# First full version of a hand-synchronised cross-attention plus MLP block: split-precision matmuls, spatial-bias softmax, and a second phase reusing the same SBUF

A Trainium2 kernel in raw Bass, reviewed for correctness before it was run.

## The reference

~~~python
import numpy as np
import jax
import jax.numpy as jnp
def _softmax(x, axis=-1):
    return jax.nn.softmax(x, axis=axis)
def _gelu(x):
    return jax.nn.gelu(x, approximate=True)
def _silu(x):
    return jax.nn.silu(x)
def _sigmoid(x):
    return jax.nn.sigmoid(x)
def _layernorm(x, axis=-1, eps=1e-05):
    m = jnp.mean(x, axis=axis, keepdims=True)
    v = jnp.var(x, axis=axis, keepdims=True)
    return (x - m) / jnp.sqrt(v + eps)
def _scatter_add(tgt, idx, src, axis=0):
    return tgt.at[idx].add(src)
def _segment_sum(src, seg, n):
    return jax.ops.segment_sum(src, seg, n)
kernel_name = 'mk_xattn_seq_d1_seqx_r2_432b35'
def setup_inputs(seed: int=0):
    np.random.seed(seed)
    _w = jnp.asarray
    def _rec_inputs():
        import jax
        import jax.numpy as jnp
        _rk = jax.random.key(seed)
        x = -0.0005207 + 1.001 * jax.random.normal(jax.random.fold_in(_rk, 1), (16, 256, 512), jnp.float32)
        _lenS = 256 - jax.random.randint(jax.random.fold_in(_rk, 7), (16,), 0, max(1, 256 // 4) + 1, jnp.int32)
        _lenS2 = 256 - jax.random.randint(jax.random.fold_in(_rk, 8), (16,), 0, max(1, 256 // 4) + 1, jnp.int32)
        _ctx_1024P = jax.random.normal(jax.random.fold_in(_rk, 11), (16, 16, 512), jnp.float32)
        _ctx_1024c = jax.random.dirichlet(jax.random.fold_in(_rk, 511), 0.3 * jnp.ones((16,), jnp.float32), (16, 256))
        _ctx_1024t = jnp.einsum('bsk,bkd->bsd', _ctx_1024c, _ctx_1024P)
        _ctx_1024t = _ctx_1024t * jax.lax.rsqrt(jnp.mean(jnp.square(_ctx_1024t)) + 1e-12) * 0.953939
        ctx_1024 = 4.13588e-05 + 0.999923 * (_ctx_1024t + 0.3 * jax.random.normal(jax.random.fold_in(_rk, 611), (16, 256, 512), jnp.float32))
        fside_BxSx2_0 = jax.random.uniform(jax.random.fold_in(_rk, 13), (16, 256, 2), jnp.float32, 0.0, 0.999707)
        fside_BxS2x2_0 = jax.random.uniform(jax.random.fold_in(_rk, 14), (16, 256, 2), jnp.float32, 0.0, 0.999884)
        _validS = jnp.arange(256)[None, :] < _lenS[:, None]
        _validS2 = jnp.arange(256)[None, :] < _lenS2[:, None]
        _causal = jnp.tril(jnp.ones((256, 256), dtype=bool))
        mask_BxS2_bf1 = jnp.ones((16, 256), dtype=bool)
        return (x, ctx_1024, fside_BxSx2_0, fside_BxS2x2_0, mask_BxS2_bf1)
    x, ctx_1024, fside_BxSx2_0, fside_BxS2x2_0, mask_BxS2_bf1 = _rec_inputs()
    def _L0_xattn_setup():
        import jax, jax.numpy as jnp
        import numpy as np
        LN_EPS = 1e-05
        def _ln(x, g, b):
            mu = jnp.mean(x, axis=-1, keepdims=True)
            var = jnp.var(x, axis=-1, keepdims=True)
            return (x - mu) * jax.lax.rsqrt(var + LN_EPS) * g + b
        key = jax.random.key(seed)
        ks = jax.random.split(key, 16)
        B, L, T, D, H = (4, 256, 1024, 512, 16)
        Dh = D * 4
        s = 0.02
        return {'queries': jax.random.normal(ks[0], (B, L, D), jnp.float32), 'tokens': jax.random.normal(ks[1], (B, T, D), jnp.float32), 'token_mask': jnp.ones((B, T), jnp.bool_), 'query_coords': jax.random.uniform(ks[2], (B, L, 2), jnp.float32), 'token_coords': jax.random.uniform(ks[3], (B, T, 2), jnp.float32), 'q_norm_g': jnp.ones((D,), jnp.float32), 'q_norm_b': jnp.zeros((D,), jnp.float32), 'kv_norm_g': jnp.ones((D,), jnp.float32), 'kv_norm_b': jnp.zeros((D,), jnp.float32), 'in_proj_w': jax.random.normal(ks[4], (3 * D, D), jnp.float32) * s, 'in_proj_b': jnp.zeros((3 * D,), jnp.float32), 'out_proj_w': jax.random.normal(ks[5], (D, D), jnp.float32) * s, 'out_proj_b': jnp.zeros((D,), jnp.float32), 'spatial_scale': jnp.ones((H,), jnp.float32), 'spatial_offset': jnp.zeros((H,), jnp.float32), 'mlp_norm_g': jnp.ones((D,), jnp.float32), 'mlp_norm_b': jnp.zeros((D,), jnp.float32), 'mlp_w1': jax.random.normal(ks[6], (Dh, D), jnp.float32) * s, 'mlp_b1': jnp.zeros((Dh,), jnp.float32), 'mlp_w2': jax.random.normal(ks[7], (D, Dh), jnp.float32) * s, 'mlp_b2': jnp.zeros((D,), jnp.float32)}
    _L0_xattn_all = _L0_xattn_setup()
    _L0_xattn_in = {k: v for k, v in _L0_xattn_all.items() if k in ('q_norm_g', 'q_norm_b', 'kv_norm_g', 'kv_norm_b', 'in_proj_w', 'in_proj_b', 'out_proj_w', 'out_proj_b', 'spatial_scale', 'spatial_offset', 'mlp_norm_g', 'mlp_norm_b', 'mlp_w1', 'mlp_b1', 'mlp_w2', 'mlp_b2')}
    del _L0_xattn_all
    return {'x': x, 'ctx_1024': ctx_1024, 'fside_BxSx2_0': fside_BxSx2_0, 'fside_BxS2x2_0': fside_BxS2x2_0, 'mask_BxS2_bf1': mask_BxS2_bf1, 'L0_xattn_q_norm_g': _L0_xattn_in['q_norm_g'], 'L0_xattn_q_norm_b': _L0_xattn_in['q_norm_b'], 'L0_xattn_kv_norm_g': _L0_xattn_in['kv_norm_g'], 'L0_xattn_kv_norm_b': _L0_xattn_in['kv_norm_b'], 'L0_xattn_in_proj_w': _L0_xattn_in['in_proj_w'], 'L0_xattn_in_proj_b': _L0_xattn_in['in_proj_b'], 'L0_xattn_out_proj_w': _L0_xattn_in['out_proj_w'], 'L0_xattn_out_proj_b': _L0_xattn_in['out_proj_b'], 'L0_xattn_spatial_scale': _L0_xattn_in['spatial_scale'], 'L0_xattn_spatial_offset': _L0_xattn_in['spatial_offset'], 'L0_xattn_mlp_norm_g': _L0_xattn_in['mlp_norm_g'], 'L0_xattn_mlp_norm_b': _L0_xattn_in['mlp_norm_b'], 'L0_xattn_mlp_w1': _L0_xattn_in['mlp_w1'], 'L0_xattn_mlp_b1': _L0_xattn_in['mlp_b1'], 'L0_xattn_mlp_w2': _L0_xattn_in['mlp_w2'], 'L0_xattn_mlp_b2': _L0_xattn_in['mlp_b2']}
def reference(x, ctx_1024, fside_BxSx2_0, fside_BxS2x2_0, mask_BxS2_bf1, L0_xattn_q_norm_g, L0_xattn_q_norm_b, L0_xattn_kv_norm_g, L0_xattn_kv_norm_b, L0_xattn_in_proj_w, L0_xattn_in_proj_b, L0_xattn_out_proj_w, L0_xattn_out_proj_b, L0_xattn_spatial_scale, L0_xattn_spatial_offset, L0_xattn_mlp_norm_g, L0_xattn_mlp_norm_b, L0_xattn_mlp_w1, L0_xattn_mlp_b1, L0_xattn_mlp_w2, L0_xattn_mlp_b2):
    import jax
    import jax.numpy as jnp
    def _L0_xattn_ref(queries, tokens, token_mask, query_coords, token_coords, q_norm_g, q_norm_b, kv_norm_g, kv_norm_b, in_proj_w, in_proj_b, out_proj_w, out_proj_b, spatial_scale, spatial_offset, mlp_norm_g, mlp_norm_b, mlp_w1, mlp_b1, mlp_w2, mlp_b2):
        import jax, jax.numpy as jnp
        import numpy as np
        LN_EPS = 1e-05
        def _ln(x, g, b):
            mu = jnp.mean(x, axis=-1, keepdims=True)
            var = jnp.var(x, axis=-1, keepdims=True)
            return (x - mu) * jax.lax.rsqrt(var + LN_EPS) * g + b
        B, L, D = queries.shape
        T = tokens.shape[1]
        H = spatial_scale.shape[0]
        hd = D // H
        q = _ln(queries, q_norm_g, q_norm_b)
        kv = _ln(tokens, kv_norm_g, kv_norm_b)
        qp = q @ in_proj_w[:D].T + in_proj_b[:D]
        kp = kv @ in_proj_w[D:2 * D].T + in_proj_b[D:2 * D]
        vp = kv @ in_proj_w[2 * D:].T + in_proj_b[2 * D:]
        qh = qp.reshape(B, L, H, hd).transpose(0, 2, 1, 3)
        kh = kp.reshape(B, T, H, hd).transpose(0, 2, 1, 3)
        vh = vp.reshape(B, T, H, hd).transpose(0, 2, 1, 3)
        scores = jnp.einsum('bhld,bhtd->bhlt', qh, kh) / np.sqrt(hd).astype(np.float32)
        diff = query_coords[:, :, None, :] - token_coords[:, None, :, :]
        dist = jnp.sqrt(jnp.maximum(jnp.sum(diff * diff, axis=-1), 0.0))
        bias = -spatial_scale[None, :, None, None] * dist[:, None] + spatial_offset[None, :, None, None]
        scores = scores + bias
        key_padding = ~token_mask
        scores = jnp.where(key_padding[:, None, None, :], -jnp.inf, scores)
        attn = jax.nn.softmax(scores, axis=-1)
        attn_out = jnp.einsum('bhlt,bhtd->bhld', attn, vh)
        attn_out = attn_out.transpose(0, 2, 1, 3).reshape(B, L, D)
        attn_out = attn_out @ out_proj_w.T + out_proj_b
        x = queries + attn_out
        h = _ln(x, mlp_norm_g, mlp_norm_b)
        h = jax.nn.gelu(h @ mlp_w1.T + mlp_b1, approximate=False)
        x = x + (h @ mlp_w2.T + mlp_b2)
        return x
    x = _L0_xattn_ref(x, ctx_1024, mask_BxS2_bf1, fside_BxSx2_0, fside_BxS2x2_0, L0_xattn_q_norm_g, L0_xattn_q_norm_b, L0_xattn_kv_norm_g, L0_xattn_kv_norm_b, L0_xattn_in_proj_w, L0_xattn_in_proj_b, L0_xattn_out_proj_w, L0_xattn_out_proj_b, L0_xattn_spatial_scale, L0_xattn_spatial_offset, L0_xattn_mlp_norm_g, L0_xattn_mlp_norm_b, L0_xattn_mlp_w1, L0_xattn_mlp_b1, L0_xattn_mlp_w2, L0_xattn_mlp_b2)
    return x
_drawn_inputs = setup_inputs
def setup_inputs(seed=0):
    import zlib
    import numpy as np
    out = dict(_drawn_inputs(seed))
    spreads = {'L0_xattn_q_norm_g': (1.0, 0.6),
     'L0_xattn_q_norm_b': (0.0, 2.0),
     'L0_xattn_kv_norm_g': (1.0, 0.6),
     'L0_xattn_kv_norm_b': (0.0, 0.42),
     'L0_xattn_in_proj_b': (0.0, 0.1),
     'L0_xattn_out_proj_b': (0.0, 0.1),
     'L0_xattn_spatial_scale': (1.0, 0.6),
     'L0_xattn_spatial_offset': (0.0, 2.0),
     'L0_xattn_mlp_norm_g': (1.0, 0.2),
     'L0_xattn_mlp_norm_b': (0.0, 0.348),
     'L0_xattn_mlp_b1': (0.0, 0.1),
     'L0_xattn_mlp_b2': (0.0, 0.1)}
    factors = {'fside_BxSx2_0': 8.0, 'fside_BxS2x2_0': 8.0}
    for name, (base, spread) in spreads.items():
        noise = np.random.default_rng([zlib.crc32(name.encode()), seed]).standard_normal(out[name].shape)
        drawn = base * np.exp(spread * noise) if base else spread * noise
        out[name] = jnp.asarray(drawn.astype(out[name].dtype))
    for name, factor in factors.items():
        out[name] = (out[name] * factor).astype(out[name].dtype)
    return out
~~~

## The kernel

A first version; none has passed the check yet.

The kernel computes the whole block in raw engine queues. Phase one does layer norm, QKV, spatially biased attention and the output projection, software-pipelined over 256 (batch, head) items; phase two runs the MLP over eight 512-token groups. Near-fp32 accuracy comes from high and low float32r parts in three passes, and from fp16 probabilities against three bf16 parts of V. Norm gains are folded into the weights and norm shifts into bias columns. Each dependency is a (semaphore, count) mark kept in `done` and waited on by the consumer's queue.

~~~python
from contextlib import ExitStack
import concourse.bass as bass
from concourse import mybir
F32 = mybir.dt.float32
F32R = mybir.dt.float32r
BF16 = mybir.dt.bfloat16
F16 = mybir.dt.float16
U8 = mybir.dt.uint8
ALU = mybir.AluOpType
ACT = mybir.ActivationFunctionType
P = 128
LN_EPS = 1e-05
P_SCALE = 2.0 ** 14
HI, LO = 0, 1
PASSES = ((HI, HI), (HI, LO), (LO, HI))
PV_PASSES = ((0, 0), (0, 1), (0, 2), (1, 0), (1, 1))
class Signal:
    def __init__(self, sem, step=1):
        self.sem, self.step, self.count = sem, step, 0
class Queue:
    def __init__(self):
        self.ops, self.seen = [], {}
    def wait(self, *marks):
        for mark in marks:
            if mark is None:
                continue
            signal, value = mark
            if self.seen.get(id(signal), 0) < value:
                self.seen[id(signal)] = value
                self.ops.append(lambda e, s=signal.sem, v=value: e.wait_ge(s, v))
    def do(self, make, signal=None):
        if signal is None:
            self.ops.append(make)
            return None
        signal.count += signal.step
        self.ops.append(lambda e, s=signal: make(e).then_inc(s.sem, s.step))
        return signal, signal.count
    def run(self, engine):
        for op in self.ops:
            op(engine)
def build_block(nc, x, ctx, tok_xy, q_xy, mask, w_qkv, w_o, w_1, w_2, cols, b_o, b_2, sp_scale, sp_offset, out, x1_dram):
    B, L, D = x.shape
    T = ctx.shape[1]
    H = sp_scale.shape[1]
    HD = D // H
    FF = w_1.shape[1]
    KT = D // P
    LC, TC = L // P, T // P
    HG, HPG = H // 4, 4
    MT = FF // P
    N_ITEMS = B * H
    GROUP_TOK = 512
    N_GROUPS = B * L // GROUP_TOK
    GT = GROUP_TOK // P
    SCORE_SCALE = float(HD) ** -0.5
    assert (L, T, D, HD, KT, HG) == (256, 256, 512, 32, 4, 4)
    es = ExitStack()
    with es:
        ARENA = 16512
        top = [ARENA]
        def sb(name, shape, dt, at=None):
            size = mybir.dt.size(dt)
            for s in shape[1:]:
                size *= s
            off = top[0] if at is None else at
            if at is None:
                top[0] += (size + 31) // 32 * 32
                assert top[0] <= 229344, (name, top[0])
            return nc.alloc_sbuf_tensor_at(name, shape, dt, offset=off)
        ident = sb("ident", [P, P], F32)
        cols_sb = sb("cols", [P, cols.shape[1]], F32)
        scale_neg = sb("scale_neg", [P, H], F32)
        offset_sb = sb("offset", [P, H], F32)
        q_neg = sb("q_neg", [P, B * LC * 2], F32)
        gq = sb("gq", [P, KT], F32)
        bias_qkv = sb("bias_qkv", [P, 12], F32)
        bias_1 = sb("bias_1", [P, MT], F32)
        neg_half = sb("neg_half", [P, 4], F32)
        stats = sb("stats", [P, 4, 6], F32)
        mean_var = sb("mean_var", [P, 4, 2], F32)
        var_eps = sb("var_eps", [P, 4], F32)
        rstd = sb("rstd", [P, 4], F32)
        phase1 = top[0]
        b_o_sb = sb("b_o", [P, D], F32)
        neg_max = sb("neg_max", [P, 4, LC], F32)
        row_sum = sb("row_sum", [P, 4, LC], F32)
        row_inv = sb("row_inv", [P, 4, LC], F32)
        w_qkv_sb = sb("w_qkv_sb", [P, 2, KT, 3 * D], F32R)
        w_o_sb = sb("w_o_sb", [P, 2, KT, D], F32R)
        xT = sb("xT", [P, 2, 2, 2, KT, L], F32R)
        stack = sb("stack", [P, 4, 2, HPG, L], F32R)
        qk_parts = sb("qk_parts", [P, 2, 2, L], F32R)
        v_parts = sb("v_parts", [P, 2, TC, 3, D], BF16)
        v_rest = sb("v_rest", [P, D], F32)
        attnT = sb("attnT", [P, 2, 2, HG, L], F32R)
        attn_y = sb("attn_y", [P, L], F32)
        raw = sb("raw", [P, 4, D], F32)
        x1_t = sb("x1_t", [P, 2, D], F32)
        dist = sb("dist", [P, 2, LC, T], F32)
        tok_rows = sb("tok_rows", [P, 2, T], F32)
        sq = sb("sq", [P, 2, LC, T], F32)
        mask_u8 = sb("mask_u8", [P, T], U8)
        mask_row = sb("mask_row", [P, T], F32)
        soft = sb("soft", [P, 4, LC, T], F32)
        PT_RING = 5
        pT = sb("pT", [P, PT_RING, 2, TC * L], F16)
        top[0] = phase1
        w_1_sb = sb("w_1_sb", [P, 2, KT, FF], F32R)
        w_2_sb = sb("w_2_sb", [P, 2, MT, D], F32R)
        hT = sb("hT", [P, 2, 2, KT, GROUP_TOK], F32R)
        hid = sb("hid", [P, 3, 2, GROUP_TOK], F32R)
        gelu = sb("gelu", [P, 2, GROUP_TOK], F32)
        x1_g = sb("x1_g", [P, 2, GT, D], F32)
        x1_n = sb("x1_n", [P, 2, D], F32)
        b_2_sb = sb("b_2", [P, D], F32)
        hT1_at = phase1 + 2 * 2 * 4 * KT * FF // 1 * 0
        w_stage = sb("w_stage", [P, 8, D], F32, at=phase1 + (2 * KT * FF + 2 * MT * D + 2 * KT * GROUP_TOK) * 4)
        def bank(name):
            return es.enter_context(nc.psum_tensor(name, [P, 512], F32))
        ps_s = [bank("ps_s0"), bank("ps_s1")]
        ps_pt = [bank("ps_pt0"), bank("ps_pt1")]
        ps_pv = bank("ps_pv")
        ps_tr = bank("ps_tr")
        ps_qk = bank("ps_qk")
        ps_vo = bank("ps_vo")
        def sig(name, step=1):
            return Signal(es.enter_context(nc.semaphore(name)), step)
        def dsig(name):
            return sig(name, 16)
        pe, act, dve, pool, sp = Queue(), Queue(), Queue(), Queue(), Queue()
        s_cols, s_small, s_bo = dsig("s_cols"), dsig("s_small"), dsig("s_bo")
        cols_in = sp.do(lambda e: e.dma_start(cols_sb[:], cols), s_cols)
        small_in = None
        for dst, src in ((scale_neg[:], sp_scale.to_broadcast([P, H])), (offset_sb[:], sp_offset.to_broadcast([P, H])),
                         (q_neg[:], q_xy)):
            small_in = sp.do(lambda e, d=dst, s=src: e.dma_start(d, s), s_small)
        G_Q, B_Q, G_KV, B_KV, B_IN, G_M, B_M, B_1 = 0, 4, 8, 12, 16, 28, 32, 36
        s_id, s_cst = sig("s_id"), sig("s_cst")
        pool.wait(pool.do(lambda e: e.memset(ident[:], 0.0), s_id))
        ident_done = pool.do(lambda e: e.affine_select(out=ident[:], in_=ident[:], compare_op=ALU.not_equal, fill=1.0,
                                                       base=0, pattern=[[-1, P]], channel_multiplier=1), s_id)
        pool.wait(ident_done)
        ones_done = pool.do(lambda e: e.memset(stack[96:97, :, 0, :, :].bitcast(F32), 1.0), s_id)
        pool.wait(ones_done)
        half_done = pool.do(lambda e: e.memset(neg_half[:], -0.5), s_id)
        dve.wait(cols_in, small_in)
        dve.do(lambda e: e.tensor_scalar(scale_neg[:], scale_neg[:], -1.0, None, ALU.mult), s_cst)
        gq_done = dve.do(lambda e: e.tensor_scalar(gq[:], cols_sb[:, G_Q:G_Q + KT], SCORE_SCALE, None, ALU.mult), s_cst)
        consts_done = dve.do(lambda e: e.tensor_scalar(q_neg[:], q_neg[:], -1.0, None, ALU.mult), s_cst)
        s_w = [dsig("s_w0"), dsig("s_w1")]
        s_w_hi, s_w_lo, s_bmm, s_bcol = sig("s_w_hi"), sig("s_w_lo"), sig("s_bmm"), sig("s_bcol")
        stages = (raw[:], soft[:].rearrange("p a b c -> p a (b c)"))
        w_lo_done = {}
        bmm_done = None
        def weight_parts(sec, k):
            if sec < 3:
                return [w_qkv_sb[:, part, k, sec * D:(sec + 1) * D] for part in (HI, LO)]
            return [w_o_sb[:, part, k, :] for part in (HI, LO)]
        for sec in range(4):
            stage = stages[sec % 2]
            src = w_o if sec == 3 else w_qkv[:, sec * D:(sec + 1) * D]
            sp.wait(w_lo_done.get(sec - 2), bmm_done if sec >= 2 else None)
            w_in = sp.do(lambda e, d=stage, s=src.rearrange("(k p) n -> p k n", p=P): e.dma_start(d, s), s_w[sec % 2])
            if sec < 3:
                b_ln = B_Q if sec == 0 else B_KV
                pe.wait(w_in, cols_in)
                for m in range(KT):
                    for k in range(KT):
                        mm = lambda e, m=m, k=k, sec=sec, st=stage, b=b_ln: e.matmul(
                            ps_tr[:, sec * KT + m:sec * KT + m + 1], st[:, k, m * P:(m + 1) * P],
                            cols_sb[:, b + k:b + k + 1], start=(k == 0), stop=(k == KT - 1))
                        last = pe.do(mm, s_bmm if (m, k) == (KT - 1, KT - 1) else None)
                bmm_done = last
            act.wait(w_in, gq_done)
            dve.wait(w_in)
            for k in range(KT):
                hi, lo = weight_parts(sec, k)
                g = {0: gq[:, k:k + 1], 3: 1.0}.get(sec, cols_sb[:, G_KV + k:G_KV + k + 1])
                hi_done = act.do(lambda e, o=hi, i=stage[:, k, :], g=g: e.activation(o, i, ACT.Copy, scale=g), s_w_hi)
                dve.wait(hi_done, gq_done)
                w_lo_done[sec] = dve.do(lambda e, o=lo, i=stage[:, k, :], g=g, h=hi: e.scalar_tensor_tensor(
                    out=o, in0=i, scalar=g, in1=h.bitcast(F32), op0=ALU.mult, op1=ALU.subtract), s_w_lo)
        stage_free = (w_lo_done[3], w_lo_done[2], bmm_done)
        bo_in = sp.do(lambda e: e.dma_start(b_o_sb[:], b_o.to_broadcast([P, D])), s_bo)
        dve.wait(bmm_done)
        dve.wait(dve.do(lambda e: e.tensor_tensor(bias_qkv[:], ps_tr[:, 0:12], cols_sb[:, B_IN:B_IN + 12], ALU.add), s_bcol))
        bcol_done = dve.do(lambda e: e.tensor_scalar(bias_qkv[:, 0:KT], bias_qkv[:, 0:KT], SCORE_SCALE, None, ALU.mult), s_bcol)
        s_raw = [dsig(f"s_raw{i}") for i in range(4)]
        s_st, s_ag, s_ve, s_rs, s_ap = sig("s_st"), sig("s_ag"), sig("s_ve"), sig("s_rs"), sig("s_ap")
        s_xtr, s_xhi, s_xlo = sig("s_xtr"), sig("s_xhi"), sig("s_xlo")
        s_qk, s_qkhi, s_qklo = sig("s_qk"), sig("s_qkhi"), sig("s_qklo")
        s_stack = [dsig(f"s_stack{i}") for i in range(4)]
        s_v, s_va, s_vr, s_vb, s_vr2, s_vc = [sig(n) for n in ("s_v", "s_va", "s_vr", "s_vb", "s_vr2", "s_vc")]
        s_xy, s_sq, s_d2, s_dist = dsig("s_xy"), sig("s_sq"), sig("s_d2"), sig("s_dist")
        s_mu, s_mrow = dsig("s_mu"), sig("s_mrow")
        s_bias, s_score, s_max, s_exp, s_inv, s_norm = [sig(n) for n in ("s_bias", "s_score", "s_max", "s_exp", "s_inv", "s_norm")]
        s_t, s_pthi, s_ptlo, s_pv, s_y, s_ahi, s_alo = [sig(n) for n in ("s_t", "s_pthi", "s_ptlo", "s_pv", "s_y", "s_ahi", "s_alo")]
        s_o, s_res, s_resb, s_x1 = sig("s_o"), [dsig("s_res0"), dsig("s_res1")], sig("s_resb"), sig("s_x1")
        s_x1st = [dsig("s_x1st0"), dsig("s_x1st1")]
        done = {}
        FIRST_USE = ("xlo_last", "qklo_last", "vo_free", "vc_last", "glo_last")
        def got(*key):
            if key not in done and (key[0] in FIRST_USE or any(i < 0 for i in key[1:])):
                return None
            return done[key]
        x_rows = x.rearrange("b (c p) d -> (b c) p d", p=P)
        c_rows = ctx.rearrange("b (c p) d -> (b c) p d", p=P)
        def load_inputs(b):
            for i in range(4):
                src = (x_rows if i < 2 else c_rows)[b * 2 + i % 2]
                sp.wait(got("xtr", b - 1, i), *(stage_free if b == 0 else ()))
                done["raw", b, i] = sp.do(lambda e, i=i, s=src: e.dma_start(raw[:, i, :], s), s_raw[i])
        def load_geometry(b):
            sp.wait(got("sq", b - 1))
            done["xy", b] = sp.do(lambda e, b=b: e.dma_start(
                tok_rows[:], tok_xy[b:b + 1].to_broadcast([P, 2, T])), s_xy)
            sp.wait(got("mrow_conv", b - 1))
            done["mask", b] = sp.do(lambda e, b=b: e.dma_start(mask_u8[96:97, :], mask[b:b + 1, :]), s_mu)
        def norm_stats(b, i):
            dve.wait(got("raw", b, i), got("ap", b - 1, 3))
            st = dve.do(lambda e, i=i: e.bn_stats(stats[:, i, :], raw[:, i, :]), s_st)
            dve.wait(st)
            done["ag", b] = dve.do(lambda e, i=i: e.bn_aggr(mean_var[:, i, :], stats[:, i, :]), s_ag)
        def norm_rstd(b):
            dve.wait(got("ag", b))
            ve = dve.do(lambda e: e.tensor_scalar(var_eps[:], mean_var[:, :, 1], LN_EPS, None, ALU.add), s_ve)
            pool.wait(ve, half_done)
            done["rstd", b] = pool.do(lambda e: e.tensor_tensor(rstd[:], var_eps[:], neg_half[:], ALU.pow), s_rs)
        def norm_apply(b, i):
            dve.wait(got("rstd", b))
            done["ap", b, i] = dve.do(lambda e, i=i: e.tensor_scalar(
                raw[:, i, :], raw[:, i, :], mean_var[:, i, 0:1], rstd[:, i:i + 1], ALU.subtract, ALU.mult), s_ap)
        def x_transpose(b, i):
            pe.wait(got("ap", b, i), got("xlo_last"), ident_done, bcol_done)
            for k in range(KT):
                tr = lambda e, i=i, k=k: e.transpose(ps_tr[:, k * P:(k + 1) * P], raw[:, i, k * P:(k + 1) * P], ident[:])
                last = pe.do(tr, s_xtr if k == KT - 1 else None)
            done["xtr", b, i] = last
        def x_parts(b, i):
            ring, which, tok = b % 2, i // 2, (i % 2) * P
            src = ps_tr[:].rearrange("p (k t) -> p k t", k=KT)
            hi = xT[:, ring, which, HI, :, tok:tok + P]
            lo = xT[:, ring, which, LO, :, tok:tok + P]
            act.wait(got("xtr", b, i), got("qk", 4 * (b - 2) + 3, 1), got("vproj", b - 2, 1))
            hi_done = act.do(lambda e, o=hi, s=src: e.activation(o, s, ACT.Copy), s_xhi)
            dve.wait(hi_done)
            done["xlo", b, i] = done["xlo_last",] = dve.do(lambda e, o=lo, s=src, h=hi: e.tensor_tensor(
                o, s, h.bitcast(F32), ALU.subtract), s_xlo)
        def qk_steps(G, which):
            b, hg = divmod(G, HG)
            ring = b % 2
            steps = []
            for k in range(KT):
                for wp, xp in PASSES:
                    first, last = (k, wp, xp) == (0, 0, 0), (k, wp, xp) == (KT - 1,) + PASSES[-1]
                    col = which * D + hg * P
                    mm = lambda e, k=k, wp=wp, xp=xp, f=first, l=last, c=col: e.matmul(
                        ps_qk[:, 0:L], w_qkv_sb[:, wp, k, c:c + P], xT[:, ring, which, xp, k, :], start=f, stop=l)
                    def step(mm=mm, f=first, l=last):
                        if f:
                            pe.wait(got("xlo", b, 2 * which + 1), got("qklo_last"), w_lo_done[which])
                        r = pe.do(mm, s_qk if l else None)
                        if l:
                            done["qk", G, which] = r
                    steps.append(step)
            return steps
        def qk_split(G, which):
            b, hg = divmod(G, HG)
            hi, lo = qk_parts[:, which, HI, :], qk_parts[:, which, LO, :]
            col = bias_qkv[:, which * KT + hg:which * KT + hg + 1]
            act.wait(got("qk", G, which), got("stack", G - 1), bcol_done)
            hi_done = act.do(lambda e, o=hi, c=col: e.activation(o, ps_qk[:, 0:L], ACT.Identity, bias=c), s_qkhi)
            dve.wait(hi_done)
            done["qklo", G, which] = done["qklo_last",] = dve.do(lambda e, o=lo, h=hi, c=col: e.scalar_tensor_tensor(
                out=o, in0=ps_qk[:, 0:L], scalar=c, in1=h.bitcast(F32), op0=ALU.add, op1=ALU.subtract), s_qklo)
        def stack_copies(G):
            b, hg = divmod(G, HG)
            slot = G % 4
            sp.wait(got("qklo", G, 0), got("qklo", G, 1), got("score", 4 * (G - 4) + 3), got("mrow", b), ones_done)
            for j in range(HPG):
                for r, (qp, kp) in enumerate(PASSES_QK):
                    base = qk_parts[32 * j:32 * j + 32, :, :, :].bitcast(F32).rearrange("p w s l -> p (w s) l")
                    src = base[:, qp:kp + 3:kp + 2 - qp, :]
                    dst = stack[32 * r:32 * r + 32, slot, :, j, :].bitcast(F32)
                    sp.do(lambda e, d=dst, s=src: e.dma_start(d, s), s_stack[slot])
            dst = stack[96:97, slot, 1, :, :].bitcast(F32)
            src = mask_row[96:97, :].rearrange("p (o t) -> p o t", o=1).to_broadcast([1, HPG, T])
            done["stack", G] = sp.do(lambda e, d=dst, s=src: e.dma_start(d, s), s_stack[slot])
        PASSES_QK = ((HI, HI), (HI, LO), (LO, HI))
        def mask_steps(b):
            row, src = mask_row[96:97, :], mask_u8[96:97, :]
            dve.wait(got("mask", b), got("stack", 4 * b - 1))
            m1 = dve.do(lambda e: e.tensor_scalar(row, src, 0.0, -3.0e38, ALU.is_equal, ALU.mult), s_mrow)
            done["mrow_conv", b] = m1
            dve.wait(m1)
            done["mrow", b] = dve.do(lambda e: e.tensor_scalar(row, row, 3.0e38, None, ALU.mult), s_mrow)
        def v_steps(b, tt):
            ring = b % 2
            steps = []
            for k in range(KT):
                for xp, wp in PASSES:
                    first, last = (k, xp, wp) == (0, 0, 0), (k, xp, wp) == (KT - 1,) + PASSES[-1]
                    mm = lambda e, k=k, wp=wp, xp=xp, f=first, l=last: e.matmul(
                        ps_vo[:], xT[:, ring, 1, xp, k, tt * P:(tt + 1) * P], w_qkv_sb[:, wp, k, 2 * D:3 * D], start=f, stop=l)
                    def step(mm=mm, f=first, l=last):
                        if f:
                            pe.wait(got("xlo", b, 3), got("vo_free"), w_lo_done[2])
                        r = pe.do(mm, s_v if l else None)
                        if l:
                            done["vproj", b, tt] = r
                    steps.append(step)
            return steps
        def v_split(b, tt):
            a, m, c = [v_parts[:, b % 2, tt, part, :] for part in range(3)]
            act.wait(got("vproj", b, tt), got("pv", 4 * (b - 2) + 3))
            va = act.do(lambda e: e.activation(a, ps_vo[:], ACT.Copy), s_va)
            dve.wait(va, got("vc_last"))
            r1 = done["vo_free",] = dve.do(lambda e: e.tensor_tensor(v_rest[:], ps_vo[:], a, ALU.subtract), s_vr)
            act.wait(r1)
            vb = act.do(lambda e: e.activation(m, v_rest[:], ACT.Copy), s_vb)
            pool.wait(r1, vb)
            done["v", b, tt] = done["vc_last",] = pool.do(lambda e: e.tensor_tensor(c, v_rest[:], m, ALU.subtract), s_vc)
        def dist_squares(b):
            act.wait(got("xy", b), consts_done, got("d2", b - 1))
            for c in range(2):
                for lc in range(LC):
                    col = (b * LC + lc) * 2 + c
                    done["sq", b] = act.do(lambda e, c=c, lc=lc, col=col: e.activation(
                        sq[:, c, lc, :], tok_rows[:, c, :], ACT.Square, bias=q_neg[:, col:col + 1]), s_sq)
        def dist_sum(b):
            dve.wait(got("sq", b), got("dist", b - 1))
            d2 = dve.do(lambda e: e.tensor_tensor(sq[:, 0, :, :], sq[:, 0, :, :], sq[:, 1, :, :], ALU.add), s_d2)
            dve.wait(d2)
            done["d2max", b] = dve.do(lambda e: e.tensor_scalar(sq[:, 0, :, :], sq[:, 0, :, :], 0.0, None, ALU.max), s_d2)
        def dist_sqrt(b):
            act.wait(got("d2max", b), got("bias", H * (b - 1) - 1))
            done["dist", b] = done["d2", b] = act.do(lambda e, b=b: e.activation(
                dist[:, b % 2, :, :], sq[:, 0, :, :], ACT.Sqrt), s_dist)
        def bias_tile(i):
            b, h = divmod(i, H)
            pool.wait(got("dist", b), got("t", i - 4), consts_done, *(stage_free if i < 4 else ()))
            done["bias", i] = pool.do(lambda e: e.tensor_scalar(
                soft[:, i % 4, :, :], dist[:, b % 2, :, :], scale_neg[:, h:h + 1], offset_sb[:, h:h + 1], ALU.mult, ALU.add), s_bias)
        def scores(i):
            b, h = divmod(i, H)
            slot, j = (i // 4) % 4, i % 4
            pe.wait(got("stack", i // 4), got("max", i - 2))
            for lc in range(LC):
                mm = lambda e, lc=lc: e.matmul(ps_s[i % 2][:, lc * T:(lc + 1) * T], stack[0:97, slot, 0, j, lc * P:(lc + 1) * P],
                                               stack[0:97, slot, 1, j, :], start=True, stop=True)
                r = pe.do(mm, s_score if lc == LC - 1 else None)
            done["score", i] = r
        def score_max(i):
            dve.wait(got("score", i), got("bias", i), got("exp", i - 4))
            for lc in range(LC):
                done["max", i] = done["max", i, lc] = dve.do(lambda e, lc=lc: e.tensor_tensor_reduce(
                    soft[:, i % 4, lc, :], ps_s[i % 2][:, lc * T:(lc + 1) * T], soft[:, i % 4, lc, :], -1.0, 3.0e38,
                    ALU.add, ALU.min, neg_max[:, i % 4, lc:lc + 1]), s_max)
        def exps(i):
            act.wait(got("inv", i - 4))
            for lc in range(LC):
                act.wait(got("max", i, lc))
                done["exp", i] = act.do(lambda e, lc=lc: e.activation(
                    soft[:, i % 4, lc, :], soft[:, i % 4, lc, :], ACT.Exp, scale=-1.0, bias=neg_max[:, i % 4, lc:lc + 1],
                    accum_out=row_sum[:, i % 4, lc:lc + 1]), s_exp)
        def inverse(i):
            dve.wait(got("exp", i), got("norm", i - 4))
            done["inv", i] = dve.do(lambda e: e.reciprocal(row_inv[:, i % 4, :], row_sum[:, i % 4, :]), s_inv)
        def normalise(i):
            pool.wait(got("inv", i))
            for lc in range(LC):
                done["norm", i] = pool.do(lambda e, lc=lc: e.tensor_scalar(
                    soft[:, i % 4, lc, :], soft[:, i % 4, lc, :], row_inv[:, i % 4, lc:lc + 1], P_SCALE, ALU.mult, ALU.mult), s_norm)
        def p_transpose(i):
            pe.wait(got("norm", i), got("ptlo", i - 2))
            for tc in range(TC):
                for lc in range(LC):
                    tr = lambda e, tc=tc, lc=lc: e.transpose(
                        ps_pt[i % 2][:, tc * L + lc * P:tc * L + (lc + 1) * P], soft[:, i % 4, lc, tc * P:(tc + 1) * P], ident[:])
                    r = pe.do(tr, s_t if (tc, lc) == (TC - 1, LC - 1) else None)
            done["t", i] = r
        def p_parts(i):
            hi, lo = pT[:, i % PT_RING, 0, :], pT[:, i % PT_RING, 1, :]
            act.wait(got("t", i), got("pv", (i - PT_RING) // 4) if i >= PT_RING else None)
            hi_done = act.do(lambda e: e.activation(hi, ps_pt[i % 2][:], ACT.Copy), s_pthi)
            dve.wait(hi_done)
            done["ptlo", i] = dve.do(lambda e: e.tensor_tensor(lo, ps_pt[i % 2][:], hi, ALU.subtract), s_ptlo)
        def attend(G):
            b, hg = divmod(G, HG)
            pe.wait(got("ptlo", 4 * G + 3), got("v", b, 1), got("y", G - 1))
            n = 0
            for tc in range(TC):
                for pp, vp in PV_PASSES:
                    for j in range(HPG):
                        h = hg * HPG + j
                        mm = lambda e, tc=tc, pp=pp, vp=vp, j=j, h=h, n=n: e.matmul(
                            ps_pv[32 * j:32 * j + 32, 0:L], v_parts[:, b % 2, tc, vp, h * HD:(h + 1) * HD],
                            pT[:, (4 * G + j) % PT_RING, pp, tc * L:(tc + 1) * L],
                            start=(n == 0), stop=(n == TC * len(PV_PASSES) - 1))
                        r = pe.do(mm, s_pv if (n, j) == (TC * len(PV_PASSES) - 1, HPG - 1) else None)
                    n += 1
            done["pv", G] = r
        def attn_parts(G):
            b, hg = divmod(G, HG)
            hi, lo = attnT[:, b % 2, HI, hg, :], attnT[:, b % 2, LO, hg, :]
            dve.wait(got("pv", G), got("alo", G - 1), bcol_done)
            y = done["y", G] = dve.do(lambda e: e.tensor_scalar(
                attn_y[:], ps_pv[:, 0:L], 1.0 / P_SCALE, bias_qkv[:, 2 * KT + hg:2 * KT + hg + 1], ALU.mult, ALU.add), s_y)
            act.wait(y, got("oproj", b - 2, 1))
            hi_done = act.do(lambda e: e.activation(hi, attn_y[:], ACT.Copy), s_ahi)
            pool.wait(hi_done)
            done["alo", G] = pool.do(lambda e: e.tensor_tensor(lo, attn_y[:], hi.bitcast(F32), ALU.subtract), s_alo)
        def o_steps(b, tt):
            steps = []
            for k in range(KT):
                for ap_, wp in PASSES:
                    first, last = (k, ap_, wp) == (0, 0, 0), (k, ap_, wp) == (KT - 1,) + PASSES[-1]
                    mm = lambda e, k=k, wp=wp, ap_=ap_, f=first, l=last: e.matmul(
                        ps_vo[:], attnT[:, b % 2, ap_, k, tt * P:(tt + 1) * P], w_o_sb[:, wp, k, :], start=f, stop=l)
                    def step(mm=mm, f=first, l=last):
                        if f:
                            pe.wait(got("alo", 4 * b + 3), got("vo_free"), w_lo_done[3])
                        r = pe.do(mm, s_o if l else None)
                        if l:
                            done["oproj", b, tt] = r
                    steps.append(step)
            return steps
        def load_residual(b, tt):
            sp.wait(got("x1st", b - 1, tt))
            r = sp.do(lambda e: e.dma_start(x1_t[:, tt, :], x_rows[b * 2 + tt]), s_res[tt])
            pool.wait(r, bo_in)
            done["res", b, tt] = pool.do(lambda e: e.tensor_tensor(x1_t[:, tt, :], x1_t[:, tt, :], b_o_sb[:], ALU.add), s_resb)
        def add_residual(b, tt):
            dve.wait(got("oproj", b, tt), got("res", b, tt))
            r = done["vo_free",] = dve.do(lambda e: e.tensor_tensor(x1_t[:, tt, :], ps_vo[:], x1_t[:, tt, :], ALU.add), s_x1)
            sp.wait(r)
            done["x1st", b, tt] = sp.do(lambda e: e.dma_start(x1_dram[b * 2 + tt], x1_t[:, tt, :]), s_x1st[tt])
        load_inputs(0)
        load_geometry(0)
        for i in range(4):
            norm_stats(0, i)
        norm_rstd(0)
        for i in range(4):
            norm_apply(0, i)
            x_transpose(0, i)
            x_parts(0, i)
        dist_squares(0)
        dist_sum(0)
        dist_sqrt(0)
        mask_steps(0)
        load_inputs(1)
        load_geometry(1)
        for G in range(3):
            for which in range(2):
                for step in qk_steps(G, which):
                    step()
                qk_split(G, which)
            stack_copies(G)
        bias_tile(0)
        for tt in range(TC):
            for step in v_steps(0, tt):
                step()
            v_split(0, tt)
        for i in range(4):
            norm_stats(1, i)
        norm_rstd(1)
        for i in range(4):
            norm_apply(1, i)
        fill_vo, fill_qk = [], []
        for n in range(N_ITEMS + 10):
            b, h = divmod(n, H)
            G, j = divmod(n, 4)
            if h in (4, 7) and 0 < b <= B:
                fill_vo += o_steps(b - 1, (h - 4) // 3)
            if h in (10, 13) and b + 1 < B:
                fill_vo += v_steps(b + 1, (h - 10) // 3)
            if j in (0, 2) and G + 3 < B * HG:
                fill_qk += qk_steps(G + 3, j // 2)
            if n < N_ITEMS:
                scores(n)
                score_max(n)
                exps(n)
            for step in fill_vo[:4]:
                step()
            fill_vo = fill_vo[4:]
            if 0 <= n - 2 < N_ITEMS:
                p_transpose(n - 2)
            if j == 2 and G >= 1 and G - 1 < B * HG:
                attend(G - 1)
            if h in (6, 9) and 0 < b <= B:
                add_residual(b - 1, (h - 6) // 3)
            if 0 <= n - 2 < N_ITEMS:
                p_parts(n - 2)
            if n < N_ITEMS:
                inverse(n)
            if 0 <= n - 1 < N_ITEMS:
                normalise(n - 1)
            if n + 1 < N_ITEMS:
                bias_tile(n + 1)
            if j == 2 and G >= 1 and G - 1 < B * HG:
                attn_parts(G - 1)
            if h in (12, 15) and b + 1 < B:
                v_split(b + 1, (h - 12) // 3)
            for step in fill_qk[:6]:
                step()
            fill_qk = fill_qk[6:]
            if h < 4 and b + 1 < B:
                x_transpose(b + 1, h)
                x_parts(b + 1, h)
            if j in (1, 3) and G + 3 < B * HG:
                qk_split(G + 3, j // 2)
                if j == 3:
                    stack_copies(G + 3)
            if h == 0 and b < B:
                for tt in range(LC):
                    load_residual(b, tt) if b == 0 else None
            if h == 10 and 0 < b < B:
                for tt in range(LC):
                    load_residual(b, tt)
            if h == 4 and b + 1 < B:
                mask_steps(b + 1)
            if h == 4 and b + 2 < B:
                load_inputs(b + 2)
            if 6 <= h < 10 and b + 2 < B:
                norm_stats(b + 2, h - 6)
            if h == 10 and b + 2 < B:
                norm_rstd(b + 2)
            if 11 <= h < 15 and b + 2 < B:
                norm_apply(b + 2, h - 11)
            if b + 1 < B:
                if h == 5:
                    dist_squares(b + 1)
                if h == 6:
                    dist_sum(b + 1)
                if h == 8:
                    dist_sqrt(b + 1)
                if h == 9 and b + 2 < B:
                    load_geometry(b + 2)
        phase1_end = (got("oproj", B - 1, 1), got("x1st", B - 1, 0), got("x1st", B - 1, 1), got("vo_free"))
        s_w1 = [dsig(f"s_w1_{i}") for i in range(4)]
        s_w2 = [dsig(f"s_w2_{i}") for i in range(4)]
        s_b2 = dsig("s_b2")
        s_w1hi, s_w1lo, s_w2hi, s_w2lo, s_b1m, s_b1 = [sig(n) for n in ("s_w1hi", "s_w1lo", "s_w2hi", "s_w2lo", "s_b1m", "s_b1")]
        s_g = [dsig(f"s_g{i}") for i in range(8)]
        s_gst, s_gag, s_gve, s_grs, s_gap = [sig(n) for n in ("s_gst", "s_gag", "s_gve", "s_grs", "s_gap")]
        s_gtr, s_ghi, s_glo = sig("s_gtr"), sig("s_ghi"), sig("s_glo")
        s_m1, s_gelu, s_hhi, s_hlo, s_m2, s_xb, s_out = [sig(n) for n in ("s_m1", "s_gelu", "s_hhi", "s_hlo", "s_m2", "s_xb", "s_out")]
        s_st2 = [dsig(f"s_st2_{i}") for i in range(8)]
        ps_acc = [ps_s[0], ps_s[1], ps_pt[0], ps_pt[1]]
        ps_m1 = [ps_pv, ps_qk]
        ps_b1 = ps_vo
        out_rows = out.rearrange("b (c p) d -> (b c) p d", p=P)
        for q in (sp, act, dve, pool, pe):
            q.wait(*phase1_end)
        b2_in = sp.do(lambda e: e.dma_start(b_2_sb[:], b_2.to_broadcast([P, D])), s_b2)
        def load_weights(m):
            r = m % 4
            sp.wait(got("w1lo", m - 4), got("b1m", m - 4), got("w2lo", m - 4))
            done["w1in", m] = sp.do(lambda e: e.dma_start(
                w_stage[:, r, :].rearrange("p (k n) -> p k n", k=KT),
                w_1[:, m * P:(m + 1) * P].rearrange("(k p) n -> p k n", p=P)), s_w1[r])
            done["w2in", m] = sp.do(lambda e: e.dma_start(w_stage[:, 4 + r, :], w_2[m * P:(m + 1) * P, :]), s_w2[r])
        def weight_tile(m):
            r = m % 4
            pe.wait(got("w1in", m), got("b1", m - 1))
            for k in range(KT):
                mm = lambda e, k=k: e.matmul(ps_b1[:, m:m + 1], w_stage[:, r, k * P:(k + 1) * P],
                                             cols_sb[:, B_M + k:B_M + k + 1], start=(k == 0), stop=(k == KT - 1))
                done["b1m", m] = pe.do(mm, s_b1m if k == KT - 1 else None)
            act.wait(got("w1in", m), got("w2in", m))
            for k in range(KT):
                hi = w_1_sb[:, HI, k, m * P:(m + 1) * P]
                hid_ = act.do(lambda e, k=k, o=hi: e.activation(o, w_stage[:, r, k * P:(k + 1) * P], ACT.Copy,
                                                                scale=cols_sb[:, G_M + k:G_M + k + 1]), s_w1hi)
                dve.wait(hid_)
                done["w1lo", m] = dve.do(lambda e, k=k, h=hi: e.scalar_tensor_tensor(
                    out=w_1_sb[:, LO, k, m * P:(m + 1) * P], in0=w_stage[:, r, k * P:(k + 1) * P],
                    scalar=cols_sb[:, G_M + k:G_M + k + 1], in1=h.bitcast(F32), op0=ALU.mult, op1=ALU.subtract), s_w1lo)
            w2hi = act.do(lambda e: e.activation(w_2_sb[:, HI, m, :], w_stage[:, 4 + r, :], ACT.Copy), s_w2hi)
            dve.wait(got("b1m", m))
            done["b1", m] = dve.do(lambda e: e.tensor_tensor(bias_1[:, m:m + 1], ps_b1[:, m:m + 1],
                                                             cols_sb[:, B_1 + m:B_1 + m + 1], ALU.add), s_b1)
            pool.wait(w2hi)
            done["w2lo", m] = pool.do(lambda e: e.tensor_tensor(w_2_sb[:, LO, m, :], w_stage[:, 4 + r, :],
                                                                w_2_sb[:, HI, m, :].bitcast(F32), ALU.subtract), s_w2lo)
        def g_load(g):
            for i in range(GT):
                sp.wait(got("gst", g - 2, i), *[got("x1st", 2 * g + 1, tt) for tt in range(2)])
                done["gin", g, i] = sp.do(lambda e, i=i: e.dma_start(x1_g[:, g % 2, i, :], x1_dram[g * GT + i]), s_g[g % 2 * 4 + i])
        def g_stats(g, i):
            dve.wait(got("gin", g, i), got("gap", g - 1, GT - 1))
            st = dve.do(lambda e: e.bn_stats(stats[:, i, :], x1_g[:, g % 2, i, :]), s_gst)
            dve.wait(st)
            done["gag", g] = dve.do(lambda e: e.bn_aggr(mean_var[:, i, :], stats[:, i, :]), s_gag)
        def g_rstd(g):
            dve.wait(got("gag", g))
            ve = dve.do(lambda e: e.tensor_scalar(var_eps[:], mean_var[:, :, 1], LN_EPS, None, ALU.add), s_gve)
            pool.wait(ve)
            done["grs", g] = pool.do(lambda e: e.tensor_tensor(rstd[:], var_eps[:], neg_half[:], ALU.pow), s_grs)
        def g_apply(g, i):
            prev = (g, i - 2) if i >= 2 else (g - 1, i + 2)
            dve.wait(got("grs", g), got("gtr", *prev))
            done["gap", g, i] = dve.do(lambda e: e.tensor_scalar(
                x1_n[:, i % 2, :], x1_g[:, g % 2, i, :], mean_var[:, i, 0:1], rstd[:, i:i + 1], ALU.subtract, ALU.mult), s_gap)
            pool.wait(got("gap", g, i), b2_in)
            done["xb", g, i] = pool.do(lambda e: e.tensor_tensor(x1_g[:, g % 2, i, :], x1_g[:, g % 2, i, :], b_2_sb[:], ALU.add), s_xb)
        def g_transpose(g, i):
            pe.wait(got("gap", g, i), got("glo_last"))
            for k in range(KT):
                tr = lambda e, k=k: e.transpose(ps_tr[:, k * P:(k + 1) * P], x1_n[:, i % 2, k * P:(k + 1) * P], ident[:])
                done["gtr", g, i] = pe.do(tr, s_gtr if k == KT - 1 else None)
            src = ps_tr[:].rearrange("p (k t) -> p k t", k=KT)
            hi, lo = [hT[:, g % 2, part, :, i * P:(i + 1) * P] for part in (HI, LO)]
            act.wait(got("gtr", g, i), got("m1", (g - 2) * MT + MT - 1),
                     *((got("w2lo", MT - 1), got("w1lo", MT - 1), got("b1m", MT - 1)) if g == 1 else ()))
            hi_done = act.do(lambda e: e.activation(hi, src, ACT.Copy), s_ghi)
            dve.wait(hi_done)
            done["glo", g, i] = done["glo_last",] = dve.do(lambda e: e.tensor_tensor(lo, src, hi.bitcast(F32), ALU.subtract), s_glo)
        def mlp_up(s):
            g, m = divmod(s, MT)
            pe.wait(got("glo", g, GT - 1), got("w1lo", m), got("gelu", s - 2))
            for k in range(KT):
                for wp, xp in PASSES:
                    first, last = (k, wp, xp) == (0, 0, 0), (k, wp, xp) == (KT - 1,) + PASSES[-1]
                    mm = lambda e, k=k, wp=wp, xp=xp, f=first, l=last: e.matmul(
                        ps_m1[s % 2][:], w_1_sb[:, wp, k, m * P:(m + 1) * P], hT[:, g % 2, xp, k, :], start=f, stop=l)
                    done["m1", s] = pe.do(mm, s_m1 if last else None)
            act.wait(got("m1", s), got("b1", m), got("hlo", s - 2))
            ge = done["gelu", s] = act.do(lambda e: e.activation(gelu[:, s % 2, :], ps_m1[s % 2][:], ACT.Gelu,
                                                                 bias=bias_1[:, m:m + 1]), s_gelu)
            act.wait(ge, got("m2", s - 3))
            hh = act.do(lambda e: e.activation(hid[:, s % 3, HI, :], gelu[:, s % 2, :], ACT.Copy), s_hhi)
            dve.wait(hh)
            done["hlo", s] = dve.do(lambda e: e.tensor_tensor(hid[:, s % 3, LO, :], gelu[:, s % 2, :],
                                                              hid[:, s % 3, HI, :].bitcast(F32), ALU.subtract), s_hlo)
        def mlp_down(s):
            g, m = divmod(s, MT)
            pe.wait(got("hlo", s), got("w2lo", m))
            for i in range(GT):
                if m == 0:
                    pe.wait(got("out", g - 1, i))
                for hp, wp in PASSES:
                    mm = lambda e, i=i, hp=hp, wp=wp: e.matmul(
                        ps_acc[i][:], hid[:, s % 3, hp, i * P:(i + 1) * P], w_2_sb[:, wp, m, :],
                        start=(m == 0 and (hp, wp) == PASSES[0]), stop=(m == MT - 1 and (hp, wp) == PASSES[-1]))
                    done["m2", s] = pe.do(mm, s_m2 if (hp, wp) == PASSES[-1] else None)
                if m == MT - 1:
                    dve.wait(got("m2", s), got("xb", g, i))
                    done["out", g, i] = dve.do(lambda e, i=i: e.tensor_tensor(
                        x1_g[:, g % 2, i, :], ps_acc[i][:], x1_g[:, g % 2, i, :], ALU.add), s_out)
                    sp.wait(got("out", g, i))
                    done["gst", g, i] = sp.do(lambda e, i=i: e.dma_start(out_rows[g * GT + i], x1_g[:, g % 2, i, :]), s_st2[g % 2 * 4 + i])
        g_load(0)
        for m in range(4):
            load_weights(m)
        for i in range(GT):
            g_stats(0, i)
        g_rstd(0)
        for i in range(GT):
            g_apply(0, i)
            g_transpose(0, i)
        for m in range(2):
            weight_tile(m)
            load_weights(m + 4)
        for s in range(N_GROUPS * MT + 1):
            g, m = divmod(s, MT)
            if s < N_GROUPS * MT:
                mlp_up(s)
            if g == 0:
                for w in (2 * m + 2, 2 * m + 3):
                    if w < MT:
                        weight_tile(w)
                    if w + 4 < MT:
                        load_weights(w + 4)
            if s >= 1:
                mlp_down(s - 1)
            if g + 1 < N_GROUPS:
                if m == 2:
                    g_load(g + 1)
                if 4 <= m < 8:
                    g_stats(g + 1, m - 4)
                if m == 8:
                    g_rstd(g + 1)
                if m in (9, 10):
                    g_apply(g + 1, m - 9)
                if 11 <= m < 15:
                    g_transpose(g + 1, m - 11)
                    if m < 13:
                        g_apply(g + 1, m - 9)
        for i in range(GT):
            for g in (N_GROUPS - 2, N_GROUPS - 1):
                sp.wait(got("gst", g, i))
        block = es.enter_context(nc.Block())
        block.sync(lambda e: sp.run(e))
        block.scalar(lambda e: act.run(e))
        block.vector(lambda e: dve.run(e))
        block.gpsimd(lambda e: pool.run(e))
        block.tensor(lambda e: pe.run(e))
def kernel(**inputs):
    import numpy as np
    import concourse.bacc as bacc
    from concourse.bass_utils import run_bass_kernel_spmd
    a = {k.replace("L0_xattn_", ""): np.asarray(v) for k, v in inputs.items()}
    x = a["x"]
    B, L, D = x.shape
    def columns(v):
        return v.reshape(-1, P).T
    lay = {
        "x": x,
        "ctx": a["ctx_1024"],
        "tok_xy": a["fside_BxS2x2_0"].transpose(0, 2, 1),
        "q_xy": a["fside_BxSx2_0"].reshape(-1, P, 2).transpose(1, 0, 2).reshape(P, -1),
        "mask": a["mask_BxS2_bf1"].view(np.uint8),
        "w_qkv": a["in_proj_w"].T,
        "w_o": a["out_proj_w"].T,
        "w_1": a["mlp_w1"].T,
        "w_2": a["mlp_w2"].T,
        "cols": np.concatenate([columns(a[n]) for n in (
            "q_norm_g", "q_norm_b", "kv_norm_g", "kv_norm_b", "in_proj_b", "mlp_norm_g", "mlp_norm_b", "mlp_b1")], axis=1),
        "b_o": a["out_proj_b"].reshape(1, -1),
        "b_2": a["mlp_b2"].reshape(1, -1),
        "sp_scale": a["spatial_scale"].reshape(1, -1),
        "sp_offset": a["spatial_offset"].reshape(1, -1),
    }
    nc = bacc.Bacc("TRN2", target_bir_lowering=False, num_devices=1)
    arrays, aps = {}, []
    for name, v in lay.items():
        arrays[f"in_{name}"] = np.ascontiguousarray(v)
        aps.append(nc.dram_tensor(f"in_{name}", v.shape, mybir.dt.from_np(v.dtype), kind="ExternalInput").ap())
    out = nc.dram_tensor("out_0", x.shape, F32, kind="ExternalOutput").ap()
    x1 = nc.dram_tensor("x1_scratch", (B * L // P, P, D), F32).ap()
    build_block(nc, *aps, out, x1)
    return run_bass_kernel_spmd(nc, [arrays], core_ids=[0]).results[0]["out_0"]
~~~

## The check

The check is the build for the chip, then a run in the instruction-level simulator with its race detector on. The run must end, and the outputs must be finite and agree with the reference within bounds. The ways it can end:

A. it passes
B. a data race: two accesses to the same memory (SBUF, PSUM or DRAM) that nothing orders, a PSUM bank conflict among them
C. a semaphore race: a wait that different increments can meet, or an increment or clear that is not ordered with a wait and can change what the wait sees
D. deadlock or hang: instructions wait on each other for ever, whether the build finds the cycle, the simulator stops, or the run times out
E. NaN or inf turns up in an output or on the way
F. wrong values: finite, but they differ from the reference by more than the check allows
G. a read of memory that was never written or still holds another tile's data, or an access out of bounds
H. the build refuses the kernel: no space, an operand or instruction that the hardware rules do not allow, or a check of the builder such as low-precision accumulation
I. the chip stops the program with an error

## The review, before the run

**Deadlock and counts.** `got` returns a recorded mark, returns None for a negative index or a first use, and otherwise raises KeyError. Every wait therefore names an increment appended earlier, so program order is a valid schedule and no cycle can form. The late lookups resolve:
- `p_parts(i)` needs `pv` of group `(i-5)//4`. At n=4G+2 that is G-2, and at n=4G+3 it is G-1, attended one trip before.
- `qk_steps` queues 12 steps and runs 6 per trip, so `qk_split` at j=1 and j=3 finds its mark.
- `fill_vo` runs 4 per trip: 4–6, 7–9, 10–12, 13–15. The tail to n=265 finishes `add_residual(15, 1)`.

**Semaphores.** Each compute semaphore has one incrementing engine. `s_stack[slot]` takes 13 DMAs (208), and every wait is for the full total. The next round on a slot waits for `score` of group G-4, which itself waited for that total. The other DMA semaphores have one transfer in flight, except `s_small`, which is awaited at its total of 48.

**SBUF.** Phase one ends at 229312, under the asserted 229344. Phase two ends at 220768. `w_stage` lies at 165472–181856, exactly `hT[:, 1]`. The g==1 wait on `w2lo`, `w1lo` and `b1m` of tile 15 covers its readers. `phase1_end` is awaited by all five queues and covers the last PE, DVE and store work, with ACT and Pool covered through `alo`.

**`mask_row`.** The rewrite waits only for stack 4b+3, while the DMA of stack 4b+2 uses another semaphore. The order still exists: `qk_split(4b+3, 0)` has ACT wait `got("stack", G - 1)`, and DVE then waits `hi_done`.

**Rings.**
- `soft` has four slots; its refill waits `t(i-4)`.
- `pT` has five slots: four for the group being attended and one for the next item.
- `qk_parts` waits for the previous stack's DMAs.
- `v_rest` waits `vc_last`.
- `xT`, `attnT`, `v_parts` and `dist` wait for their last reader two batches back.
- `hid`, `gelu`, `x1_n` and `x1_g` are likewise covered.

**PSUM.** All eight banks are used. Wherever ACT and DVE both read a bank, DVE waits for ACT's mark and PE waits for DVE's. The four open groups in `ps_pv` lie in different 32-partition quadrants; the Trainium skill's PSUM page says first-matmul clearing is per bank and quadrant, so they do not disturb each other. The 12 bias columns in `ps_tr` are finished one group at a time. The `ps_acc` banks hold one group each across 16 trips.

**Same-engine read after write.** The code waits on its own marks at `bn_stats` to `bn_aggr`, the distance sum and max, the two mask steps, gelu to `hid`, and the `bias_qkv` pair.

**Layouts and numerics.** `base[:, qp:kp+3:kp+2-qp, :]` selects rows (0,2), (0,3), (1,2), the three intended products. Row 96 multiplies 1.0 by a mask value of -0.0. `tensor_tensor_reduce` gives -(s+bias) and its minimum, so `Exp` with scale -1 and that bias is at most 1. Probabilities times 2^14 stay within fp16. V's bias is added after normalisation, which is valid because rows sum to one. Gelu is the exact form in both the reference and the kernel.

**Least trusted.** `stack` is a float32r matmul operand, yet it is filled by DMAs and a memset through `.bitcast(F32)`. The values are already rounded by ACT and DVE, and the bitcast avoids a casting DMA, which the Trainium skill's DMA page restricts to the GpSimd path. A builder that insists on a float32r producer could refuse it. Lesser build doubts are Pool `pow` and float32r outputs, the positional `tensor_tensor_reduce`, the bf16-by-fp16 matmul, and the output tile at partition 96. No line shown proves any of these illegal.

Chances: A 0.55, B 0.08, C 0.03, D 0.03, E 0.02, F 0.08, G 0.02, H 0.18, I 0.01.

Forecast: A

## The result

The version passed the check.

## Why

The run shows only that the whole version passes. No earlier try or run with a part left out is shown, so the reasons below come from the code and every slip named is not run.

**No cycle.** Each wait takes a mark that `do` has already returned, and `got` raises KeyError for most missing keys. Program order is therefore a valid schedule for the five in-order queues. The loop length matters: `range(N_ITEMS + 10)` ends at n=265, where h=9 runs `add_residual(15, 1)`. With `+ 9`, neither `got("oproj", B - 1, 1)` nor `got("x1st", B - 1, 1)` would have a mark, and the first of them would raise KeyError while the kernel is built.

**The `vo_free` mark.** `ps_vo` serves both the V and the output projections, and `vo_free` means only "the latest reader appended so far". The spacing makes that the right reader. Twelve steps at four per trip fill trips 4–6, 7–9, 10–12 and 13–15, and the bank is read in trips 6, 9, 12 and 15. Moving `add_residual` from h=6 to h=7 would put it after that trip's `fill_vo[:4]`. The next group's first step would then take an older mark, and PE could write a bank that DVE was still reading, with no KeyError.

**`mask_row`.** `mask_steps(b)` waits for `got("stack", 4 * b - 1)`, but the other stack DMAs of batch b-1 use other semaphores. They are ordered because `qk_split` has ACT wait for `got("stack", G - 1)`, and DVE waits for ACT's `hi_done` before it reaches the mask steps. Without that ACT wait, `qk_parts` could be rewritten under running DMAs.

**`stack` counts.** Each slot takes 4×3+1 = 13 DMAs, 208 per round. The wait is for the full total, and the next round waits for `got("score", 4 * (G - 4) + 3)`. Keeping the mark of an earlier DMA in the round would have made the wait partial.

**The `pT` ring.** At n=4G+2 `attend(G-1)` needs items 4G-4 to 4G-1, while `p_parts` writes item 4G. Five slots hold both. `got("pv", (i - PT_RING) // 4)` resolves to G-2 there and to G-1 on the next trip. With four slots and the same formula, item 4G would need `pv` of group G-1; the trip appends `attend(G-1)` before that `p_parts`, so the loss would be overlap.

**PSUM accumulation.** In `attend` four groups are open at once, but each writes its own 32 partitions, `ps_pv[32 * j:32 * j + 32, 0:L]`, and clearing works per bank and quadrant. In the bias matmuls all columns share quadrants, so with these `start` flags `m` must stay the outer loop. With `k` outside, each later `start` would clear the bits of earlier columns, and their next matmul would overwrite instead of add.

**Reused SBUF.** `w_stage` occupies 165472–181856, which is exactly `hT[:, 1]`. The `g == 1` wait on `w2lo`, `w1lo` and `b1m` of the last tile covers its PE, ACT, DVE and Pool readers. `phase1_end` is awaited on all five queues before phase two reuses the arena.

**Numbers.** High and low parts keep the products near fp32. A probability is at most 1, so times 2^14 it is at most 16384, within fp16. The row minimum of -(score+bias) makes every `Exp` argument at most zero.

**Not settled.** `mask_BxS2_bf1` is all ones, so the masked branch, where -3.0e38 times 3.0e38 must become -inf, was never exercised. The run also does not show the error margin, nor which waits are redundant.

## On a chip

A simulator pass leaves open the accuracy of the table functions on silicon: the Trainium skill's ScalarE activation page measures `Exp` off by up to 165 ULP and gives `Sqrt` a loose generation budget, and nothing shown says whether the simulator models those errors. No chip run is shown, so speed and the behaviour of the float32r splits there are also open.

## The review in hindsight

The forecast was right. The deciding step was the observation that `got` hands out only marks already recorded, "so program order is a valid schedule and no cycle can form", followed by checking each reused buffer for its last reader. The `mask_row` paragraph was the best single check: it found that the named wait is on one semaphore only, then located an order for the others in `qk_split`.

The 0.18 on H rested on operand rules that no line shown proves or refutes; the pass shows that the builder accepted the bitcast fills of `stack`, Pool `pow`, the bf16-by-fp16 matmul and the output at partition 96.

Two gaps are real. The review listed the `fill_vo` trips only as a KeyError question, although `vo_free` is a latest-mark key: a misplaced reader would give a stale mark and a race that no KeyError reports. It also noted that row 96 carries -0.0 without saying that the all-ones mask leaves the masked branch untested.

## What to carry to other kernels

In hand-synchronised queues, separate marks looked up by exact index from marks that mean "the latest so far": the first kind fails loudly when missing (here except at a negative index, which means no wait), the second can silently name the wrong reader, so count the trips between writer, reader and next writer. When one wait must cover DMAs on several semaphores, trace each semaphore to a wait that the engine has really passed. For PSUM groups open together in one bank, check that they lie in different 32-partition quadrants, or finish each group before the next one starts.
